# A change to a kernel

A Trainium2 kernel in raw Bass. Each change is traced through the code before it is run; then its result is given, and at the end why.

## The inputs

From the reference program:

~~~python
kernel_name = 'mk_sandwich_d1_jaxref_r4_83e46d'
_drawn_inputs = setup_inputs
def setup_inputs(seed: int=0):
    np.random.seed(seed)
    _w = jnp.asarray
    def _L0_attn_setup():
        import jax, jax.numpy as jnp
        import numpy as np
        D_MODEL = 256
        NUM_HEADS = 16
        HEAD_DIM = D_MODEL // NUM_HEADS
        key = jax.random.key(seed)
        ks = jax.random.split(key, 5)
        B, S = (1, 1024)
        scale = 0.02
        return {'x': jax.random.normal(ks[0], (B, S, D_MODEL), dtype=jnp.float32), 'w_q': jax.random.normal(ks[1], (D_MODEL, D_MODEL), dtype=jnp.float32) * scale, 'w_k': jax.random.normal(ks[2], (D_MODEL, D_MODEL), dtype=jnp.float32) * scale, 'w_v': jax.random.normal(ks[3], (D_MODEL, D_MODEL), dtype=jnp.float32) * scale, 'w_o': jax.random.normal(ks[4], (D_MODEL, D_MODEL), dtype=jnp.float32) * scale}
    _L0_attn_in = _L0_attn_setup()
    def _L0_ffn_setup():
        import jax, jax.numpy as jnp
        import numpy as np
        DIM = 256
        def _reference_tuple_inner(x, W_r, W_k, W_v, mu_r, mu_k):
            B, T, C = x.shape
            x_prev = jnp.concatenate([jnp.zeros((B, 1, C), x.dtype), x[:, :-1, :]], axis=1)
            xr = mu_r * x + (1.0 - mu_r) * x_prev
            xk = mu_k * x + (1.0 - mu_k) * x_prev
            r = jax.nn.sigmoid(jnp.einsum('btc,dc->btd', xr, W_r))
            k = jnp.einsum('btc,dc->btd', xk, W_k)
            k_act = jnp.square(jax.nn.relu(k))
            out = r * jnp.einsum('btc,dc->btd', k_act, W_v)
            new_state = x[:, -1, :]
            return (out, new_state)
        key = jax.random.key(seed)
        ks = jax.random.split(key, 6)
        B, T, C = (8, 512, DIM)
        x = jax.random.normal(ks[0], (B, T, C), dtype=jnp.float32)
        s = 1.0 / np.sqrt(C)
        W_r = jax.random.uniform(ks[1], (C, C), jnp.float32, -s, s)
        W_k = jax.random.uniform(ks[2], (C, C), jnp.float32, -s, s)
        W_v = jax.random.uniform(ks[3], (C, C), jnp.float32, -s, s)
        mu_r = jax.random.uniform(ks[4], (C,), jnp.float32)
        mu_k = jax.random.uniform(ks[5], (C,), jnp.float32)
        return {'x': x, 'W_r': W_r, 'W_k': W_k, 'W_v': W_v, 'mu_r': mu_r, 'mu_k': mu_k}
    _L0_ffn_in = _L0_ffn_setup()
    _d = {'L0_attn_x': _L0_attn_in['x'], 'L0_attn_w_q': _L0_attn_in['w_q'], 'L0_attn_w_k': _L0_attn_in['w_k'], 'L0_attn_w_v': _L0_attn_in['w_v'], 'L0_attn_w_o': _L0_attn_in['w_o'], 'L0_ffn_W_r': _L0_ffn_in['W_r'], 'L0_ffn_W_k': _L0_ffn_in['W_k'], 'L0_ffn_W_v': _L0_ffn_in['W_v'], 'L0_ffn_mu_r': _L0_ffn_in['mu_r'], 'L0_ffn_mu_k': _L0_ffn_in['mu_k']}
    _x0 = _d['L0_attn_x']
    _d['L0_attn_x'] = jax.random.normal(jax.random.fold_in(jax.random.key(seed), 1), (8, 1024, 256), dtype=_x0.dtype)
    del _x0
    return _d
def setup_inputs(seed=0):
    import zlib
    import numpy as np
    out = dict(_drawn_inputs(seed))
    spreads = {}
    factors = {}
    for name, (base, spread) in spreads.items():
        noise = np.random.default_rng([zlib.crc32(name.encode()), seed]).standard_normal(out[name].shape)
        drawn = base * np.exp(spread * noise) if base else spread * noise
        out[name] = jnp.asarray(drawn.astype(out[name].dtype))
    for name, factor in factors.items():
        out[name] = (out[name] * factor).astype(out[name].dtype)
    return out
~~~

## The kernel

This version passes the check below. Parts that the changes do not touch are left out, as marked.

~~~python
from contextlib import ExitStack
import itertools
import concourse.bass as bass
import numpy as np
from concourse import mybir
F32 = mybir.dt.float32
F32R = mybir.dt.float32r
I32 = mybir.dt.int32
ALU = mybir.AluOpType
ACT = mybir.ActivationFunctionType
AX = mybir.AxisListType
B, S, D, H = 8, 1024, 256, 16
EPS = 1e-5
SCALE = 0.25
RANGE = 40.0
TERMS = ((0, 0), (0, 1), (1, 0))
Q_RUNS = ((0, 0, 2), (2, 1, 1))
K_RUNS = ((0, 0, 1), (1, 0, 2))
ROWS, SHIFT = 50, 48
W_NAMES = ("wq", "wk", "wv", "wo", "wkf", "wvf", "wr")
UNITS = 2 * B
STEPS = 32 * UNITS
PAIRED = 12
# ... lines 24 to 26 left out
EVEN = "V3 T0 y0 y1 Q00 K00 T1 z Q01 K01 k0 k1 r0 r1 v0 v1"
ODD = "Q10 K10 y0 y1 Q11 K11 V0 z V1 V2 k0 k1 r0 r1 v0 v1"
FIRST = {2: "V2", 3: "K01", 4: "V3", 5: "Q10", 6: "K10", 7: "K11", 8: "Q01", 9: "Q11", 12: "T0", 18: "T1", 20: "Q00",
         22: "K00", 24: "Q01", 26: "K01"}
NEXT_TO_LAST = {2: "V3", 4: "y0", 6: "y1", 14: "z", 20: "k0", 22: "k1", 24: "r0", 26: "r1", 28: "v0", 30: "v1"}
# ... lines 32 to 38 stand in the diff
FIRST_SPREADS = {2: [(1, (0, 1), (0,))], 6: [(1, (1,), (1,))], 7: [(2, (0, 1), (0,))], 8: [(2, (1,), (1,))],
                 10: [(3, (0, 1), (0,)), (3, (1,), (1,))], 16: [(qd, (0,), (1,)) for qd in range(4)]}
def owner(word, u):
    if word[0] in "TQK" or word in ("V0", "V1", "V2"):
# ... lines 43 to 45 left out
    word, n = piece
# ... lines 47 to 50 left out
    return dict(k1=(i + 2,), v0=(i + 1,), v1=(i + 2,), T00=(i + 1,), T10=(i + 1,)).get(word, ())
# ... lines 52 to 65 left out
    for i, (u, word) in begins.items():
        if word[0] in "Tz" and len(word) < 3:
            turns[i:i + 2] = [(word + str(c), owner(word, u)) for c in range(2)]
    for i, (u, word) in begins.items():
# ... lines 70 to 72 left out
        at = [i] if i < 9 else [i, i + 1]
# ... lines 74 to 79 left out
        for stage, j in enumerate(quad_at(g)):
# ... lines 81 to 90 left out
        for stage, j in enumerate(later_at(end[0][0], i) if end else ()):
# ... lines 92 to 94 left out
HALVES, TURNS, ENDS, RESTS = plan()
# ... lines 96 to 99 left out
def banks():
    of, freed = {}, {}
    free = [(4 + k, None) for k in range(3)]
    def take(user, banks_free):
        of[user], freed[user] = banks_free.pop(0)
    def left(piece):
        return of[piece], ("bank", piece)
    for word in ALONE:
# ... lines 108 to 110 left out
        for word in ALONE_IN.get(i, ()):
            take((word, 0), free)
            free.append(left((word, 0)))
        half = HALVES[i][0]
# ... lines 115 to 121 left out
    fifth, free = free[0], free[1:]
    at = {0: ("exp", PAIRED, 0), 1: ("exp", PAIRED, 1), 2: ("exp", PAIRED, 2), 3: ("exp", PAIRED, 3), 4: fifth[1]}
    number = [0, 1, 2, 3, fifth[0]]
    def take_for(i, j):
        k = HEAD_BANKS[i % 2][j]
        of[i, j], freed[i, j], at[k] = number[k], at[k], ("exp", i, j)
    for i in range(PAIRED, STEPS, 2):
# ... lines 129 to 134 left out
        elif HALVES[i][0]:
            take(HALVES[i][0][0], free)
        for user in ahead_heads(i):
# ... lines 138 to 151 stand in the diff
        return self
# ... lines 153 to 157 left out
        self.at, self.values, self.counting = {}, {}, True
    def up(self, sem, *names, by=1):
        value = self.values[sem.name] = self.values.get(sem.name, 0) + by
        for name in names:
            assert self.counting or self.at[name] == (sem, value), name
            self.at[name] = (sem, value)
        return sem, by
# ... lines 165 to 168 left out
        self.engine, self.events, self.passed = engine, events, {}
    def wait_ge(self, *names):
        highest = {}
        for name in names:
            sem, value = self.events.of(name)
            if sem is not None and value > highest.get(sem.name, (None, 0))[1]:
                highest[sem.name] = sem, value
        for key, (sem, value) in highest.items():
            if value > self.passed.get(key, 0):
                self.passed[key] = value
                self.engine.wait_ge(sem, value)
def sandwich_kernel(nc, x, wpack, consts, out):
    with ExitStack() as ctx:
        def sb(name, shape, dt=F32):
            return ctx.enter_context(nc.sbuf_tensor(name, shape, dt))
        def sem(name):
            return ctx.enter_context(nc.semaphore(name))
        WH = sb("WH", [128, 7, 2, 256], F32R)
        WL = sb("WL", [128, 7, 2, 256], F32R)
# ... lines 188 to 193 stand in the diff
        xB = [sb(f"xB{i}", [128, 4, 256]) for i in range(2)]
        xnT = [sb(f"xnT{i}", [128, 2, 1024], F32R) for i in range(2)]
        A = sb("A", [128, 1024])
        Bf = [sb(f"B{i}", [128, 1024], F32R) for i in range(2)]
        C = [sb(f"C{i}", [128, 1024], F32R) for i in range(2)]
        Z = sb("Z", [128, 2, 516])
        CC = sb("CC", [128, 2, 16, 32])
        On = sb("On", [128, 512])
        T = [sb(f"T{i}", [128, 512]) for i in range(2)]
        cT = [sb(f"cT{i}", [128, 1024], F32R) for i in range(2)]
        parts = [[sb(f"p{i}{j}", [128, 512])[:, :] for j in range(2)] for i in range(2)]
        parts.append([Z[:, :, :].rearrange("p a b -> p (a b)")[:, j * 512:j * 512 + 512] for j in range(2)])
        scratch = [sb(f"scratch{i}", [128, 512]) for i in range(3)]
        QS = [sb(f"QS{i}", [128, 2, 1024], F32R) for i in range(4)]
        KS = [sb(f"KS{i}", [128, 2, 1024], F32R) for i in range(4)]
        PT = [sb(f"PT{i}", [128, 4, 512]) for i in range(3)]
        V = [sb(f"V{i}", [128, 8, 16, 17]) for i in range(2)]
# ... lines 211 to 215 left out
        mvh = sb("mvh", [128, 4, 2])
        veh = sb("veh", [128, 4])
        rsh = sb("rsh", [128, 4])
        rec = sb("rec", [128, 16])
        gsm = sb("gsm", [128, 8])
        carry = sb("carry", [128, 2])
        flag = sb("flag", [1, 1], I32)
        mx = sb("mx", [128, 16])
        top_hi, top_lo = sb("top_hi", [16, 128]), mask[0:16, :]
        scr = nc.dram_tensor("scr", [2, 16, 2, 16, 1024], F32, kind="Internal").ap()
# ... lines 226 to 237 stand in the diff
        pieces = [(word, 0) for word in ALONE]
        for i in range(STEPS):
# ... lines 240 to 245 left out
        pe_wrote, act_wrote, dve_wrote, pool_wrote = (sem(f"{n}_wrote") for n in ("pe", "act", "dve", "pool"))
        consts_in, wide_in = sem("consts_in"), sem("wide_in")
        weights_in = [sem(f"weights_in{i}") for i in range(4)]
        xa_in = [sem(f"xa_in{i}") for i in range(2)]
        xb_in = [sem(f"xb_in{i}") for i in range(2)]
        out_stored = [sem(f"out_stored{i}") for i in range(2)]
# ... lines 252 to 257 stand in the diff
        up = events.up
        def wait_all(e, names):
            for name in names:
                e.wait_ge(*events.of(name))
        def weights_here(w):
            return "weights_in", W_NAMES.index(w) // 2
        def part_of(piece):
            def buffer(p):
                return "QK".index(p[0][0]) if p[1] else SENT.index(p[0]) % 3
            mine = [p for p in pieces if p[0][0] in "QK" and buffer(p) == buffer(piece)]
            at = mine.index(piece)
            return buffer(piece), mine[at - 1] if at else None
        def in_quad(b, qd, i, n):
# ... lines 271 to 276 stand in the diff
            kind, at = word[0], [int(d) for d in word[1:]]
            name = dict(Q="wq", K="wk", V="wv", y="wo", k="wkf", r="wr", v="wvf").get(kind)
            w = None if name is None else W_NAMES.index(name)
            src = dict(Q=xnT, K=xnT, V=xnT, D=xnT, E=xnT, y=cT, k=C, r=Bf, v=C)[kind]
# ... lines 281 to 302 left out
        def tensor(e):
# ... lines 304 to 340 left out
            def alone(piece):
                if piece[0][0] in "Tz":
                    turn(piece)
                    return
                operands_here(piece)
                if freed[piece]:
                    p.wait_ge(freed[piece])
                for cols, still, moving, start, stop in moving_of(*piece)(rows_of(2)):
                    ins = e.matmul(PM[bank[piece]][:, cols], still, moving, start=start, stop=stop,
                                   skip_group_check=True)
                ins.then_inc(*up(pe_wrote, ("piece", piece)))
# ... lines 352 to 432 left out
            def period(i):
# ... lines 434 to 446 left out
                if ahead:
# ... lines 448 to 451 left out
                    for one in ahead[1:3]:
                        score(*one)
# ... lines 454 to 461 stand in the diff
                for t in range(2):
# ... lines 463 to 484 left out
            for i in range(PAIRED):
# ... lines 486 to 492 left out
                scores(i + 1, 1)
# ... lines 494 to 505 stand in the diff
                if i >= STEPS:
                    return
                j, k, at = numbers[0], numbers[-1], bank[i, numbers[0]]
# ... lines 509 to 518 left out
            def first(word):
# ... lines 520 to 538 left out
                elif word[0] == "V":
                    g, = at
                    p.wait_ge(("V_ones",))
                    e.activation(V[0][:, 2 * g:2 * g + 2, :, 0:16], m[:, :].rearrange("p (t h r) -> p t h r", t=2, h=16),
                                 ACT.Copy).then_inc(*up(act_wrote, ("bank", piece), ("V", 0, g)))
                else:
                    u, _ = part_of(piece)
                    e.activation(parts[u][0].bitcast(F32R), m[:, :], ACT.Copy).then_inc(*up(act_wrote, ("hi", piece)))
# ... lines 547 to 558 stand in the diff
                p.wait_ge(("values", 8 * g + 7), ("On_turned", g - 1) if g else ("warm", 5))
# ... lines 560 to 563 left out
            def last_outputs(g):
                for h in range(2):
                    x_ = slice(256 * h, 256 * h + 256)
# ... lines 567 to 591 left out
            for i in range(PAIRED, STEPS, 2):
# ... lines 593 to 599 left out
                for (word, n), stage in ENDS[i + 1]:
                    if word[0] == "r":
                        sigmoids(n, int(word[1]))
# ... lines 603 to 640 stand in the diff
            def note(*names):
                return up(dve_wrote, *names)
            def quiet():
                return up(dve_wrote, ("dve", next(named)))
            def ln1_stats(b, g):
                ts = range(4 * g, 4 * g + 4)
# ... lines 647 to 657 left out
            def lower(dst, whole, hi, wait, *names):
                p.wait_ge(wait)
                e.tensor_tensor(dst, whole, hi, ALU.subtract).then_inc(*note(*names))
# ... lines 661 to 666 left out
                    e.tensor_scalar(place(w), place(w), 0.5, None, ALU.mult).then_inc(*note(("halved",)))
# ... lines 668 to 690 left out
            def norm_stats(what, u, g, src, *waits):
                for t in range(2):
                    p.wait_ge(*waits)
                    e.bn_stats(sth[:, 2 * g + t, :], src(t)).then_inc(*note((what, "stats", u, g, t)))
                for t in range(2):
                    p.wait_ge((what, "stats", u, g, t))
                    e.bn_aggr(mvh[:, 2 * g + t, :], sth[:, 2 * g + t, :]).then_inc(*note((what, "mean", u, g, t)))
            def normed(what, u, g, t, dst, src, *waits):
                n = 2 * g + t
                p.wait_ge((what, "r", u, g), *waits)
                e.tensor_scalar(dst, src, mvh[:, n, 0:1], rsh[:, n:n + 1], ALU.subtract, ALU.mult) \
                    .then_inc(*note((what, u, g, t)))
# ... lines 703 to 714 left out
                    e.tensor_copy(On[:, :], m[:, :]).then_inc(*note(("bank", piece)))
# ... lines 716 to 775 left out
            def last_quad():
# ... lines 777 to 782 left out
                def divided(h):
# ... lines 784 to 789 left out
                    e.tensor_tensor(CC[:, 1, y, 16:32], view[:, :, 0:16], over, ALU.mult) \
                        .then_inc(*note(("last_CC", h)))
# ... lines 792 to 819 stand in the diff
                        p.wait_ge(("off_taken", u - 1, g))
                    e.tensor_tensor(gsm[:, ts], mvh[:, ts, 0], rsh[:, ts], ALU.mult).then_inc(*note(("off", u, g)))
                    for t in range(2):
                        n = 2 * g + t
# ... lines 824 to 831 stand in the diff
                        normed("xn2", u, g, t, At[:, 2 * g + t, :], xB[hf][:, 2 * g + t, :], *a_free(u))
                    up(dve_wrote, ("xn2", u, g), by=0)
# ... lines 834 to 838 left out
            def mixed(u, c, dst, col, wait, name, *more):
                p.wait_ge(wait, *more)
                e.scalar_tensor_tensor(out=dst, in0=scratch[(1 + 4 * u + c) % 3][:, :], scalar=mu[:, col + c:col + c + 1],
                                       in1=Z[:, c, 0:512], op0=ALU.mult, op1=ALU.add).then_inc(*note(name))
            def after_z(piece, stage):
# ... lines 844 to 856 stand in the diff
                        e.memset(Z[:, c, 0:1], 0.0).then_inc(*note(("Z0", u, c)))
# ... lines 858 to 867 stand in the diff
                elif stage < 3:
                    c, both = stage - 1, slice((stage - 1) * 512, stage * 512)
# ... lines 870 to 874 left out
                    e.tensor_copy(C[0][:, both], A[:, both]).then_inc(*note(("xk_hi", u, c)))
# ... lines 876 to 880 left out
                    e.tensor_copy(Bf[0][:, both], diff).then_inc(*note(("xr_hi", u, c)))
                    lower(Bf[1][:, both], diff, Bf[0][:, both].bitcast(F32), ("xr_hi", u, c), ("xr", u, c),
                          ("lent", 1 + 4 * u + c))
            def last_mix(u):
                both = [slice(0, 512), slice(512, 1024)]
# ... lines 886 to 926 stand in the diff
                (word, u), g = piece, int(piece[0][1])
                for n in (2 * g, 2 * g + 1):
                    p.wait_ge(("xn2", u, g), ("off", u, g))
                    e.tensor_scalar(xB[u % 2][:, n, :], xB[u % 2][:, n, :], gsm[:, n:n + 1], None, ALU.subtract) \
# ... lines 931 to 940 stand in the diff
                    norm_stats("v", u, g, lambda t: At[:, 2 * g + t, :], ("product", u, g))
# ... lines 942 to 951 stand in the diff
            e.memset(On[:, :], 1.0).then_inc(*note(("On", "ones")))
            e.memset(V[0][:, :, :, 16:17], 1.0).then_inc(*quiet())
            e.memset(V[1][:, :, :, 16:17], 1.0).then_inc(*note(("V_ones",)))
# ... lines 955 to 994 left out
            for i in range(STEPS):
# ... lines 996 to 1010 left out
                if hf == 1 and s in LN1_AT and b + 2 < B:
# ... lines 1012 to 1028 stand in the diff
                ts = slice(2 * g, 2 * g + 2)
                p.wait_ge((what, "mean", u, g, 1))
                e.tensor_scalar(veh[:, ts], mvh[:, ts, 1], EPS, None, ALU.add).then_inc(*up(pool_wrote, (what, "v", u, g)))
                p.wait_ge((what, "v", u, g))
                e.tensor_tensor(rsh[:, ts], veh[:, ts], half[:, 0:2], ALU.pow) \
                    .then_inc(*up(pool_wrote, (what, "r", u, g)))
# ... lines 1035 to 1063 left out
                    e.tensor_tensor(r, r, r, ALU.mult).then_inc(*up(pool_wrote, ("square", n, t)))
# ... lines 1065 to 1079 left out
            for i in range(STEPS):
                u, s = i // 32, i % 32
                b, hf = u // 2, u % 2
                for piece, stage in ENDS[i] + RESTS[i]:
                    after(piece, stage)
                if u == 0 and s in (4, 6):
# ... lines 1086 to 1094 stand in the diff
            lately = {0: [], 1: []}
# ... lines 1096 to 1161 left out
            for i in range(STEPS):
# ... lines 1163 to 1171 left out
                for (word, n), stage in RESTS[i]:
                    if word == "v1" and stage == 1:
# ... lines 1174 to 1179 stand in the diff
                if b + 2 < B and (hf, s) == (0, 20):
# ... lines 1181 to 1194 left out
        for engine in (tensor, scalar, vector, gpsimd, sync):
            engine(Blank())
        events.counting, events.values = False, {}
# ... lines 1198 to 1203 left out
def kernel(**inputs):
# ... lines 1205 to 1208 left out
    def rows(a, order=_np.arange(256)):
# ... lines 1210 to 1218 left out
    wpack = _np.ascontiguousarray(_np.concatenate(packed + mus + wide, axis=1))
    consts = _np.concatenate([(p[:, None] == p[None, :]), (p[:, None] // 16 == p[None, :] // 16)],
                             axis=1).astype(_np.float32)
    arrays = {"x_dram": _np.ascontiguousarray(inputs["L0_attn_x"]), "w_dram": wpack, "c_dram": consts}
    nc = _bacc.Bacc("TRN2", target_bir_lowering=False, num_devices=1, dynamic_dma_scratch_size=256)
    args = [nc.dram_tensor(n, a.shape, _mybir.dt.from_np(a.dtype), kind="ExternalInput").ap()
# ... lines 1225 to 1229 left out
~~~

## The check

Each version is built for the chip and then run in the instruction-level simulator with its race detector on. The run must end, and the outputs must be finite and agree with the reference within bounds. A version can fail by a data race, a semaphore race, a deadlock, NaN or inf, wrong values, a read of memory that it has not written, or a refusal by the build. The simulator fills memory that was never written with NaN and refuses most reads of bytes that still belong to an earlier tile. The race detector takes semaphore waits and drains, with what follows from them, as order. Queue order serves between TensorE's matmuls and transposes, except in the row-tile case below; on another engine it does not order a compute instruction's write after an earlier compute instruction's read, whatever the distance. It also counts as data races, when nothing orders them, two engines on one PSUM bank and 32-partition quadrant, reads included; two matmuls from different row tiles of one tiling mode into one bank and quadrant; and two Pool instructions in which different Q7 cores both read or both write the same 16 partitions, the cores being counted from each operand's start partition. A wait on an engine's compute instruction covers its earlier compute instructions. Most reads of SBUF or PSUM bytes last written under another tensor's name are refused, padding included.

## Change 1, to the kernel above

~~~diff
--- before.py
+++ after.py
@@ -32,7 +32,7 @@
 LAST = {4: "y0", 6: "y1", 12: "z", 16: "k0", 18: "k1", 20: "r0", 22: "r1", 24: "v0", 26: "v1"}
 ALONE = ("T00", "T01", "D00", "E00", "T10", "D10", "T11", "E10", "V0", "E01", "E11")
 ALONE_IN = {0: ("V1", "Q00"), 1: ("K00",)}
-TAIL = ("y0", "y1", "z0", "z1", "k0", "k1", "r0", "r1", "v0", "v1")
+TAIL = ("y0", "z00", "z01", "k00", "k01", "r0", "v0", "y1", "z10", "z11", "k10", "k11", "r1", "v1")
 SENT = ("Q00", "K00", "K01", "Q10", "K10", "K11", "Q01", "Q11")
 LN1_AT = (3, 5, 26, 28)
 SPREAD_AT = (12, 18, 26)
@@ -138,14 +138,16 @@
             take_for(*user)
         if not TURNS[i]:
             free += [left(piece) for piece, _ in ENDS[i + 1]]
-    of[TAIL[0], UNITS - 1], freed[TAIL[0], UNITS - 1] = number[4], at[4]
-    for word in TAIL:
-        if word != TAIL[0]:
-            take((word, UNITS - 1), free)
-        if word == "z0":
-            free += [left((f"y{t}", UNITS - 1)) for t in range(2)]
-        if word[0] != "y":
-            free.append(left((word, UNITS - 1)))
+    u = UNITS - 1
+    of["y0", u], freed["y0", u] = number[4], at[4]
+    take(("y1", u), free)
+    for word, k in (("z00", 0), ("z01", 1), ("z10", 3)):
+        of[word, u], freed[word, u] = k, at[k]
+    take(("z11", u), free)
+    of["k01", u], freed["k01", u] = 2, at[2]
+    of["k11", u], freed["k11", u] = 7, ("last_On", 1)
+    for word, before in (("k00", "y0"), ("k10", "y1"), ("r0", "z00"), ("v0", "z01"), ("r1", "z10"), ("v1", "z11")):
+        of[word, u], freed[word, u] = left((before, u))
     return of, freed
 class Blank:
     def same(self, *args, **named):
@@ -188,6 +190,7 @@
         ident = sb("ident", [128, 128])
         mask = sb("mask", [128, 128])
         mu = sb("mu", [128, 4])
+        others = sb("others", [128, 4])
         ones = sb("ones", [128, 1])
         half = sb("half", [128, 8])
         xA = sb("xA", [128, 8, 256])
@@ -226,12 +229,13 @@
         PB = ctx.enter_context(nc.psum_tensor("M", [128, 7, 512], F32))
         PO = ctx.enter_context(nc.psum_tensor("O", [128, 512], F32))
         PS = [PB[:, 2 * i:2 * i + 2, :] for i in range(2)]
-        PM = [PB[:, k, :] for k in range(7)]
+        PM = [*(PB[:, k, :] for k in range(7)), PO[:, :]]
         At = A[:, :].rearrange("p (t c) -> p t c", t=4)
         xb_flat = [xB[i][:, :, :].rearrange("p t c -> p (t c)") for i in range(2)]
         wide = CC[:, :, :, :].rearrange("p m y r -> p (m y r)")
-        idle = xA[:, 0:2, :].rearrange("p t c -> p (t c)")
         m0, m1 = PS[0][:, 0, 0:256], PS[0][:, 1, 0:256]
+        whole, acts, gates = (X[:, :, :].rearrange("p a b -> p (a b)") for X in (xA, PT[0], PT[1]))
+        mixes = V[0][:, :, :, :].rearrange("p t h r -> p (t h r)")[:, 0:2048]
         gram = scratch[0][:, 0:256]
         heads = [(b, qd, hf, kt) for b in range(B) for hf in range(2) for qd in range(4) for kt in range(8)]
         bank, freed = banks()
@@ -252,6 +256,7 @@
         quad_in = [sem(f"quad_in{i}") for i in range(4)]
         first_in = [sem(f"first_in{i}") for i in range(10)]
         rows_in, rows0_in = sem("rows_in"), sem("rows0_in")
+        whole_in = sem("whole_in")
         part_stored = [sem(f"part_stored{i}") for i in range(3)]
         top_pe, top_dve, top_sp = sem("top_pe"), sem("top_dve"), sem("top_sp")
         events = Events()
@@ -271,6 +276,12 @@
             if b == qd == 0 and not (i == 0 and n == 1):
                 return [("direct", i, p, n) for p in range(2)]
             return [("in_quad", b, qd, i, n)]
+        def whole_of(w, c, cols=slice(0, 256)):
+            at = 512 * (W_NAMES.index(w) - 3) + 256 * c
+            return whole[:, at + cols.start:at + cols.stop]
+        def group(buffer, second, g, c=None, t=None):
+            at = 1024 * second + 512 * g + (0 if c is None else 256 * c) + (0 if t is None else 128 * t)
+            return buffer[:, at:at + (512 if c is None else 256 if t is None else 128)]
         def rows_of(a):
             return slice(64 * a, 64 * a + 64) if a < 2 else slice(0, 128)
         def moving_of(word, n):
@@ -454,8 +465,78 @@
                 halves()
                 for one in ahead[3:5]:
                     score(*one)
+                if not ahead:
+                    tail_y_begins(0)
                 values(i)
                 values(i + 1)
+            u = UNITS - 1
+            def tail_y_begins(g):
+                piece, w = (f"y{g}", u), W_NAMES.index("wo")
+                p.wait_ge(("cT", u, 0, 0), ("cT", u, 0, 1), ("parted", "wo"))
+                if freed[piece]:
+                    p.wait_ge(freed[piece])
+                for t in range(2):
+                    tokens = slice((2 * g + t) * 128, (2 * g + t) * 128 + 128)
+                    for k, (i, j) in enumerate(TERMS):
+                        ins = e.matmul(PM[bank[piece]][:, 256 * t:256 * t + 256], cT[i][:, tokens], (WH, WL)[j][:, w, 0, :],
+                                       start=(t == 0 and k == 0), stop=False, skip_group_check=True)
+                ins.then_inc(*up(pe_wrote, ("half", piece)))
+            def tail_y(g):
+                piece = (f"y{g}", u)
+                p.wait_ge(("last_T", g), ("whole",))
+                for t in range(2):
+                    at = 256 * g + 128 * t
+                    ins = e.matmul(PM[bank[piece]][:, 256 * t:256 * t + 256], T[1][:, at:at + 128], whole_of("wo", 1),
+                                   start=False, stop=True, skip_group_check=True)
+                ins.then_inc(*up(pe_wrote, ("piece", piece)))
+            def tail_z(g):
+                for c in range(2):
+                    piece = (f"z{g}{c}", u)
+                    m = PM[bank[piece]]
+                    if freed[piece]:
+                        p.wait_ge(freed[piece])
+                    if g == 0:
+                        p.wait_ge(("carry", u - 1, c), ("consts",))
+                        e.matmul(m[:, 0:1], ident[:, :], carry[:, c:c + 1], start=True, stop=True) \
+                            .then_inc(*up(pe_wrote, ("before", u, g, c)))
+                    else:
+                        p.wait_ge(("xn2", u, 0, 1))
+                        e.matmul(m[:, 0:1], At[:, 1, c * 128:c * 128 + 128], ident[:, 127:128], start=True, stop=True) \
+                            .then_inc(*up(pe_wrote, ("before", u, g, c)))
+                for t in range(2):
+                    for c in range(2):
+                        piece = (f"z{g}{c}", u)
+                        p.wait_ge(("xn2", u, g, t))
+                        e.transpose(PM[bank[piece]][:, 1 + 128 * t:129 + 128 * t],
+                                    At[:, 2 * g + t, c * 128:c * 128 + 128], ident[:, :]) \
+                            .then_inc(*up(pe_wrote, *([("piece", piece)] if t else [("z_first", piece)])))
+            def tail_k(g):
+                for mt in range(2):
+                    piece = (f"k{g}{mt}", u)
+                    p.wait_ge(freed[piece])
+                    for c in range(2):
+                        p.wait_ge(("xk", u, g, c))
+                        e.matmul(PM[bank[piece]][:, 0:256],
+                                 whole_of("wkf", c, slice(128 * mt, 128 * mt + 128)), group(mixes, 0, g, c),
+                                 start=(c == 0), stop=(c == 1)) \
+                            .then_inc(*up(pe_wrote, ("piece" if c else "k_first", piece)))
+            def tail_gate(word, g):
+                piece = (f"{word}{g}", u)
+                p.wait_ge(freed[piece])
+                if word == "r":
+                    p.wait_ge(("xr", u, g, 0), ("xr", u, g, 1))
+                else:
+                    p.wait_ge(("kact", u, g, 0), ("kact", u, g, 1), ("halved", "whole"))
+                for t in range(2):
+                    for c in range(2):
+                        rows = group(mixes, 1, g, c, t) if word == "r" else group(acts, 0, g, c, t)
+                        ins = e.matmul(PM[bank[piece]][:, 256 * t:256 * t + 256], rows,
+                                       whole_of("wr" if word == "r" else "wvf", c), start=(c == 0), stop=(c == 1))
+                ins.then_inc(*up(pe_wrote, ("piece", piece)))
+            def fill(n):
+                for k in range(n):
+                    p.wait_ge(*[("exp", STEPS - n_, j) for n_ in (1, 2) for j in range(4)], ("whole",))
+                    e.matmul(PS[1][:, 0, :], ident[:, :], whole[:, 0:512], start=True, stop=True)
             warmed = itertools.count()
             warm(3)
             for n, m in ((0, m0), (1, m1)):
@@ -494,12 +575,21 @@
                 values(i)
             for i in range(PAIRED, STEPS, 2):
                 period(i)
-            for fillers, words in ((3, ("y0", "y1")), (8, ("z0", "z1")), (5, TAIL[4:])):
-                for k in range(fillers):
-                    p.wait_ge(*[("exp", STEPS - n, j) for n in (1, 2) for j in range(4)], ("xn", B - 1, 0))
-                    e.matmul(PS[1][:, 0, :], ident[:, :], idle, start=True, stop=True)
-                for word in words:
-                    alone((word, UNITS - 1))
+            tail_y_begins(1)
+            fill(2)
+            tail_y(0)
+            fill(1)
+            tail_y(1)
+            fill(8)
+            tail_z(0)
+            fill(1)
+            tail_k(0)
+            tail_z(1)
+            tail_gate("r", 0)
+            tail_k(1)
+            tail_gate("v", 0)
+            tail_gate("r", 1)
+            tail_gate("v", 1)
         def scalar(e):
             p = Program(e, events)
             def exponentials(i, *numbers):
@@ -547,12 +637,8 @@
             def sigmoids(u, g):
                 piece = (f"r{g}", u)
                 p.wait_ge(("piece", piece))
-                if u == UNITS - 1:
-                    p.wait_ge(("values", STEPS - 1))
-                    sg = PT[0][:, g, :]
-                else:
-                    p.wait_ge(("mixed", u, 0), ("mixed", u, 1), ("carry", u, 0), ("carry", u, 1))
-                    sg = Z[:, :, :].rearrange("p a b -> p (a b)")[:, g * 512:g * 512 + 512]
+                p.wait_ge(("mixed", u, 0), ("mixed", u, 1), ("carry", u, 0), ("carry", u, 1))
+                sg = Z[:, :, :].rearrange("p a b -> p (a b)")[:, g * 512:g * 512 + 512]
                 e.activation(sg, PM[bank[piece]][:, :], ACT.Tanh, scale=0.5) \
                     .then_inc(*up(act_wrote, ("bank", piece), ("sig", u, g)))
             def outputs(g):
@@ -603,38 +689,39 @@
                 exponentials(i + 2, 2, 3)
                 exponentials(i + 3, 1)
             last_outputs(STEPS // 8 - 1)
-            u, tail = UNITS - 1, UNITS * 8
-            for h in range(2):
-                to = slice(512 + 256 * h, 768 + 256 * h)
-                p.wait_ge(("last_T", h), ("piece", ("y1", u - 1)))
-                e.activation(cT[0][:, to], T[1][:, 256 * h:256 * h + 256], ACT.Copy) \
-                    .then_inc(*up(act_wrote, ("last_cT_hi", h)))
-            for c in range(2):
-                piece = (f"z{c}", u)
-                p.wait_ge(("piece", piece), ("product", u - 1, 1))
-                e.activation(Z[:, c, 1:513], PM[bank[piece]][:, :], ACT.Copy) \
-                    .then_inc(*up(act_wrote, ("bank", piece), ("Z", u, c)))
-            for t in range(2):
-                cols = slice(512 * t, 512 * t + 512)
-                p.wait_ge(("sum_k", u, t), ("piece", ("v1", u - 1)))
-                e.activation(C[0][:, cols], A[:, cols], ACT.Copy).then_inc(*up(act_wrote, ("xk_hi", u, t)))
-            for t in range(2):
-                cols = slice(512 * t, 512 * t + 512)
-                p.wait_ge(("mixed", u, t), ("piece", ("r1", u - 1)))
-                e.activation(Bf[0][:, cols], scratch[(1 + 4 * u + t) % 3][:, :], ACT.Copy) \
-                    .then_inc(*up(act_wrote, ("xr_hi", u, t)))
-            for t in range(2):
-                piece, n = (f"k{t}", u), 1 + 4 * u + 2 + t
-                p.wait_ge(("piece", piece), ("lent", n - 3))
-                e.activation(scratch[n % 3][:, :], PM[bank[piece]][:, :], ACT.Relu) \
-                    .then_inc(*up(act_wrote, ("bank", piece), ("relu", u, t)))
-            for t in range(2):
-                cols = slice(512 * t, 512 * t + 512)
-                p.wait_ge(("square", u, t), ("piece", ("k1", u)))
-                e.activation(C[0][:, cols], scratch[(1 + 4 * u + 2 + t) % 3][:, :], ACT.Copy) \
-                    .then_inc(*up(act_wrote, ("kact_hi", u, t)))
-            for g in range(2):
-                sigmoids(u, g)
+            u = UNITS - 1
+            def scaled(name, col, g):
+                for c in range(2):
+                    piece = (f"z{g}{c}", u)
+                    p.wait_ge(("piece", piece), ("consts",), *([("xk", u, g, c)] if name == "r" else []))
+                    e.activation(group(mixes, name == "r", g, c), PM[bank[piece]][:, 1:257], ACT.Identity,
+                                 scale=mu[:, col + c:col + c + 1]).then_inc(*up(act_wrote, ("scaled", name, g, c)))
+            def tail_sigmoids(g):
+                piece = (f"r{g}", u)
+                p.wait_ge(("piece", piece))
+                e.activation(group(gates, 0, g), PM[bank[piece]][:, :], ACT.Tanh, scale=-0.5) \
+                    .then_inc(*up(act_wrote, ("sig", u, g)))
+            def centred(g):
+                for t in range(2):
+                    n = 2 * g + t
+                    p.wait_ge(("v", "mean", u, g, t))
+                    e.activation(group(gates, 1, g, t), group(acts, 1, g, t), ACT.Identity, scale=-1.0, bias=mvh[:, n, 0:1]) \
+                        .then_inc(*up(act_wrote, ("centred", g, t)))
+            def tail_relu(g):
+                for mt in range(2):
+                    p.wait_ge(("piece", (f"k{g}{mt}", u)))
+                    e.activation(group(acts, 0, g, mt), PM[bank[f"k{g}{mt}", u]][:, 0:256], ACT.Relu) \
+                        .then_inc(*up(act_wrote, ("relu", u, g, mt)))
+            scaled("k", 2, 0)
+            scaled("r", 0, 0)
+            tail_relu(0)
+            scaled("k", 2, 1)
+            scaled("r", 0, 1)
+            tail_relu(1)
+            tail_sigmoids(0)
+            centred(0)
+            tail_sigmoids(1)
+            centred(1)
         def vector(e):
             p = Program(e, events)
             named = itertools.count()
@@ -792,28 +879,21 @@
                     p.wait_ge(("last_CC", h))
                     e.transpose(at[:, x_], CC[:, 1, y, :].rearrange("p y r -> p (y r)")) \
                         .then_inc(*note(("last_T", h)))
-                def rest(h):
-                    x_, to = slice(256 * h, 256 * h + 256), slice(512 + 256 * h, 768 + 256 * h)
-                    lower(cT[1][:, to], at[:, x_], cT[0][:, to].bitcast(F32), ("last_cT_hi", h), ("cT", UNITS - 1, 1, h))
                 turned(0)
                 divided(0)
                 turned(1)
-                rest(0)
                 divided(1)
-                rest(1)
             def a_free(u):
                 return [("added", u - 1, 1)] if u else []
             def after_y(piece, stage):
                 (word, u), g = piece, int(piece[0][1])
-                hf, m, ts = u % 2, PM[bank[piece]], slice(2 * g, 2 * g + 2)
-                copy, here = A[:, 512 * g:512 * g + 512], ("piece", piece)
-                if stage == 0 and u < UNITS - 1:
+                hf, ts = u % 2, slice(2 * g, 2 * g + 2)
+                m = A[:, 512 * g:512 * g + 512]
+                if stage == 0:
                     p.wait_ge(("piece", piece), *a_free(u))
-                    e.tensor_copy(copy, m[:, :]).then_inc(*note(("bank", piece)))
-                if u < UNITS - 1:
-                    m, here = copy, ("bank", piece)
+                    e.tensor_copy(m, PM[bank[piece]][:, :]).then_inc(*note(("bank", piece)))
                 if stage == 0:
-                    norm_stats("y", u, g, lambda t: m[:, t * 256:t * 256 + 256], here)
+                    norm_stats("y", u, g, lambda t: m[:, t * 256:t * 256 + 256], ("bank", piece))
                 elif stage == 1:
                     p.wait_ge(("y", "r", u, g), ("y", "mean", u, g, 1))
                     if u:
@@ -824,8 +904,7 @@
                         p.wait_ge(("y", "r", u, g), ("xB", u), ("off", u, g))
                         e.scalar_tensor_tensor(out=xB[hf][:, n, :], in0=m[:, t * 256:t * 256 + 256],
                                                scalar=rsh[:, n:n + 1], in1=xB[hf][:, n, :], op0=ALU.mult, op1=ALU.add) \
-                            .then_inc(*note(*([("bank", piece)] if t and u == UNITS - 1 else []),
-                                            *([("with_y", u, g)] if t else [("with_y_first", u, g)])))
+                            .then_inc(*note(("with_y", u, g) if t else ("with_y_first", u, g)))
                     norm_stats("xn2", u, g, lambda t: xB[hf][:, 2 * g + t, :], ("with_y", u, g))
                 else:
                     for t in range(2):
@@ -844,13 +923,12 @@
                 (word, u), c = piece, int(piece[0][1])
                 m = PM[bank[piece]]
                 if stage == 0:
-                    if u < UNITS - 1:
-                        p.wait_ge(("piece", piece))
-                        if u:
-                            p.wait_ge(("product", u - 1, 1))
-                        else:
-                            p.wait_ge(*[("stored", (w, 0)) for w in SENT if SENT.index(w) % 3 == 2][-1:])
-                        e.tensor_copy(Z[:, c, 1:513], m[:, :]).then_inc(*note(("bank", piece), ("Z", u, c)))
+                    p.wait_ge(("piece", piece))
+                    if u:
+                        p.wait_ge(("product", u - 1, 1))
+                    else:
+                        p.wait_ge(*[("stored", (w, 0)) for w in SENT if SENT.index(w) % 3 == 2][-1:])
+                    e.tensor_copy(Z[:, c, 1:513], m[:, :]).then_inc(*note(("bank", piece), ("Z", u, c)))
                     if u % 2 == 0:
                         if u:
                             p.wait_ge(("product", u - 1, 1))
@@ -858,10 +936,9 @@
                     else:
                         p.wait_ge(("carry", u - 1, c))
                         e.tensor_copy(Z[:, c, 0:1], carry[:, c:c + 1]).then_inc(*note(("Z0", u, c)))
-                    if u < UNITS - 1:
-                        p.wait_ge(("Z", u, c), ("Z0", u, c))
-                        e.tensor_copy(carry[:, c:c + 1], Z[:, c, 512:513]).then_inc(*note(("carry", u, c)))
-                    if u >= UNITS - 2:
+                    p.wait_ge(("Z", u, c), ("Z0", u, c))
+                    e.tensor_copy(carry[:, c:c + 1], Z[:, c, 512:513]).then_inc(*note(("carry", u, c)))
+                    if u == UNITS - 2:
                         difference(u, c)
                         if c:
                             last_mix(u)
@@ -886,41 +963,31 @@
                 diff = [scratch[(1 + 4 * u + t) % 3][:, :] for t in range(2)]
                 for t in range(2):
                     mixed(u, t, A[:, both[t]], 2, ("difference", u, t), ("sum_k", u, t), ("piece", ("z1", u)))
-                if u < UNITS - 1:
-                    for t in range(2):
-                        p.wait_ge(("sum_k", u, t), ("piece", ("v1", u - 1)))
-                        e.tensor_copy(C[0][:, both[t]], A[:, both[t]]).then_inc(*note(("xk_hi", u, t)))
+                for t in range(2):
+                    p.wait_ge(("sum_k", u, t), ("piece", ("v1", u - 1)))
+                    e.tensor_copy(C[0][:, both[t]], A[:, both[t]]).then_inc(*note(("xk_hi", u, t)))
                 for t in range(2):
                     lower(C[1][:, both[t]], A[:, both[t]], C[0][:, both[t]].bitcast(F32), ("xk_hi", u, t), ("xk", u, t))
                 for t in range(2):
                     mixed(u, t, diff[t], 0, ("sum_k", u, t), ("mixed", u, t))
-                if u < UNITS - 1:
-                    for t in range(2):
-                        p.wait_ge(("mixed", u, t), ("piece", ("r1", u - 1)))
-                        e.tensor_copy(Bf[0][:, both[t]], diff[t]).then_inc(*note(("xr_hi", u, t)))
+                for t in range(2):
+                    p.wait_ge(("mixed", u, t), ("piece", ("r1", u - 1)))
+                    e.tensor_copy(Bf[0][:, both[t]], diff[t]).then_inc(*note(("xr_hi", u, t)))
                 for t in range(2):
                     lower(Bf[1][:, both[t]], diff[t], Bf[0][:, both[t]].bitcast(F32), ("xr_hi", u, t), ("xr", u, t),
                           ("lent", 1 + 4 * u + t))
-            def squared(u, t):
-                r = scratch[(1 + 4 * u + 2 + t) % 3][:, :]
-                p.wait_ge(("relu", u, t))
-                e.tensor_tensor(r, r, r, ALU.mult).then_inc(*note(("square", u, t)))
             def after_k(piece, stage):
                 (word, u), t = piece, int(piece[0][1])
                 n = 1 + 4 * u + 2 + t
                 if stage == 0:
-                    if u == UNITS - 1:
-                        squared(u, t)
-                        return
                     p.wait_ge(("piece", piece), ("lent", n - 3))
                     e.tensor_scalar(scratch[n % 3][:, :], PM[bank[piece]][:, :], 0.0, None, ALU.max) \
                         .then_inc(*note(("bank", piece), ("relu", u, t)))
                     return
                 for t in range(2):
                     r, cols = scratch[(1 + 4 * u + 2 + t) % 3][:, :], slice(512 * t, 512 * t + 512)
-                    if u < UNITS - 1:
-                        p.wait_ge(("square", u, t), ("piece", piece))
-                        e.tensor_copy(C[0][:, cols], r).then_inc(*note(("kact_hi", u, t)))
+                    p.wait_ge(("square", u, t), ("piece", piece))
+                    e.tensor_copy(C[0][:, cols], r).then_inc(*note(("kact_hi", u, t)))
                     lower(C[1][:, cols], r, C[0][:, cols].bitcast(F32), ("kact_hi", u, t), ("kact", u, t),
                           ("lent", 1 + 4 * u + 2 + t))
             def after_r(piece, stage):
@@ -931,10 +998,9 @@
                         .then_inc(*note(*([("off_taken", u, g)] if n % 2 else [("off_first", u, g)])))
             def after_v(piece, stage):
                 (word, u), g = piece, int(piece[0][1])
-                hf, ts, cols = u % 2, slice(2 * g, 2 * g + 2), slice(512 * g, 512 * g + 512)
+                cols = slice(512 * g, 512 * g + 512)
                 if stage == 0:
-                    sg = PT[0][:, g, :] if u == UNITS - 1 else \
-                        Z[:, :, :].rearrange("p a b -> p (a b)")[:, g * 512:g * 512 + 512]
+                    sg = Z[:, :, :].rearrange("p a b -> p (a b)")[:, g * 512:g * 512 + 512]
                     p.wait_ge(("piece", piece), ("sig", u, g), ("xk", u, 0), ("xk", u, 1))
                     e.scalar_tensor_tensor(out=A[:, cols], in0=sg, scalar=1.0, in1=PM[bank[piece]][:, :], op0=ALU.add,
                                            op1=ALU.mult).then_inc(*note(("bank", piece), ("product", u, g)))
@@ -942,10 +1008,6 @@
                     return
                 for t in range(2):
                     normed("v", u, g, t, At[:, 2 * g + t, :], At[:, 2 * g + t, :])
-                if u == UNITS - 1:
-                    p.wait_ge(("v", u, g, 1), ("off_taken", u, g))
-                    e.tensor_tensor(xB[hf][:, ts, :], xB[hf][:, ts, :], At[:, ts, :], ALU.add) \
-                        .then_inc(*note(("added", u, g)))
             after = dict(T=after_T, Q=after_QK, K=after_QK, V=after_V, q=after_quad, y=after_y, z=after_z, k=after_k,
                          r=after_r, v=after_v)
             flags = []
@@ -1012,17 +1074,72 @@
                     k = LN1_AT.index(s)
                     (ln1_stats, ln1_norm)[k % 2](b + 2, k // 2)
             u = UNITS - 1
+            def tail_stats(what, g, src, *waits):
+                ts = slice(2 * g, 2 * g + 2)
+                norm_stats(what, u, g, src, *waits)
+                p.wait_ge((what, "mean", u, g, 1))
+                e.tensor_scalar(veh[:, ts], mvh[:, ts, 1], EPS, None, ALU.add).then_inc(*note((what, "v", u, g)))
+            def tail_y_stats(g):
+                tail_stats("y", g, lambda t: PM[bank[f"y{g}", u]][:, 256 * t:256 * t + 256], ("piece", (f"y{g}", u)))
+            def tail_y_added(g):
+                piece, ts = (f"y{g}", u), slice(2 * g, 2 * g + 2)
+                p.wait_ge(("y", "r", u, g), ("off_taken", u - 1, g))
+                e.tensor_tensor(gsm[:, ts], mvh[:, ts, 0], rsh[:, ts], ALU.mult).then_inc(*note(("off", u, g)))
+                for t in range(2):
+                    n = 2 * g + t
+                    p.wait_ge(("xB", u))
+                    e.scalar_tensor_tensor(out=xB[1][:, n, :], in0=PM[bank[piece]][:, t * 256:t * 256 + 256],
+                                           scalar=rsh[:, n:n + 1], in1=xB[1][:, n, :], op0=ALU.mult, op1=ALU.add) \
+                        .then_inc(*note(*([("bank", piece), ("with_y", u, g)] if t else [("with_y_first", u, g)])))
+                p.wait_ge(("off", u, g))
+                tail_stats("xn2", g, lambda t: xB[1][:, 2 * g + t, :], ("with_y", u, g))
+            def tail_normed(g):
+                for t in range(2):
+                    normed("xn2", u, g, t, At[:, 2 * g + t, :], xB[1][:, 2 * g + t, :], *a_free(u))
+            def tail_mixed(name, col, g):
+                for c in range(2):
+                    piece, to = (f"z{g}{c}", u), group(mixes, name == "r", g, c)
+                    p.wait_ge(("scaled", name, g, c), ("others",))
+                    e.scalar_tensor_tensor(out=to, in0=PM[bank[piece]][:, 0:256], scalar=others[:, col + c:col + c + 1],
+                                           in1=to, op0=ALU.mult, op1=ALU.add) \
+                        .then_inc(*note(("x" + name, u, g, c), *([("bank", piece)] if name == "r" else [])))
+            def tail_k_act(g):
+                for mt in range(2):
+                    k = group(acts, 0, g, mt)
+                    p.wait_ge(("relu", u, g, mt))
+                    e.tensor_tensor(k, k, k, ALU.mult).then_inc(*note(("kact", u, g, mt)))
+            def tail_product(g):
+                to = group(acts, 1, g)
+                p.wait_ge(("piece", (f"v{g}", u)), ("sig", u, g))
+                e.scalar_tensor_tensor(out=to, in0=group(gates, 0, g), scalar=1.0, in1=PM[bank[f"v{g}", u]][:, :],
+                                       op0=ALU.subtract, op1=ALU.mult).then_inc(*note(("product", u, g)))
+                tail_stats("v", g, lambda t: group(acts, 1, g, t), ("product", u, g))
+            def tail_added(g):
+                for t in range(2):
+                    n = 2 * g + t
+                    p.wait_ge(("v", "r", u, g), ("centred", g, t), ("off_taken", u, g))
+                    e.scalar_tensor_tensor(out=xB[1][:, n, :], in0=group(gates, 1, g, t), scalar=rsh[:, n:n + 1],
+                                           in1=xB[1][:, n, :], op0=ALU.mult, op1=ALU.add) \
+                        .then_inc(*note(("added", u, g) if t else ("added_first", u, g)))
+            p.wait_ge(("consts",))
+            e.tensor_scalar(others[:, :], mu[:, :], -1.0, 1.0, ALU.mult, ALU.add).then_inc(*note(("others",)))
             last_quad()
-            for stage in range(3):
-                for word in ("y0", "y1"):
-                    after_y((word, u), stage)
-            for word in ("z0", "z1", "k0", "k1"):
-                after[word[0]]((word, u), 0)
-            after_k(("k1", u), 1)
-            for word in ("r0", "r1", "v0", "v1"):
-                after[word[0]]((word, u), 0)
-            for word in ("v0", "v1"):
-                after_v((word, u), 1)
+            tail_y_stats(0)
+            tail_y_stats(1)
+            tail_y_added(0)
+            tail_y_added(1)
+            tail_normed(0)
+            tail_mixed("k", 2, 0)
+            tail_normed(1)
+            tail_mixed("r", 0, 0)
+            tail_k_act(0)
+            tail_mixed("k", 2, 1)
+            tail_mixed("r", 0, 1)
+            tail_k_act(1)
+            tail_product(0)
+            tail_added(0)
+            tail_product(1)
+            tail_added(1)
         def gpsimd(e):
             p = Program(e, events)
             def rsqrt(what, u, g):
@@ -1086,9 +1203,27 @@
                     ln1_rsqrt(1, s // 2 - 2)
                 if hf == 1 and s in LN1_AT[::2] and b + 2 < B:
                     ln1_rsqrt(b + 2, LN1_AT.index(s) // 2)
-            for what in ("y", "xn2", "v"):
-                for g in range(2):
-                    rsqrt(what, UNITS - 1, g)
+            u = UNITS - 1
+            def tail_rsqrt(what, g):
+                ts = slice(2 * g, 2 * g + 2)
+                p.wait_ge((what, "v", u, g))
+                e.tensor_tensor(rsh[:, ts], veh[:, ts], half[:, 0:2], ALU.pow).then_inc(*up(pool_wrote, (what, "r", u, g)))
+            def off_taken(g):
+                for n in (2 * g, 2 * g + 1):
+                    p.wait_ge(("xn2", u, g, 1), ("off", u, g))
+                    e.tensor_scalar(xB[1][:, n, :], xB[1][:, n, :], gsm[:, n:n + 1], None, ALU.subtract) \
+                        .then_inc(*up(pool_wrote, ("off_taken" if n % 2 else "off_first", u, g)))
+            p.wait_ge(("whole",))
+            e.tensor_scalar(whole[:, 1024:1536], whole[:, 1024:1536], 0.5, None, ALU.mult) \
+                .then_inc(*up(pool_wrote, ("halved", "whole")))
+            tail_rsqrt("y", 0)
+            tail_rsqrt("y", 1)
+            tail_rsqrt("xn2", 0)
+            tail_rsqrt("xn2", 1)
+            off_taken(0)
+            off_taken(1)
+            tail_rsqrt("v", 0)
+            tail_rsqrt("v", 1)
         def sync(e):
             p = Program(e, events)
             flags = []
@@ -1174,6 +1309,9 @@
                         p.wait_ge(("added", n, 0), ("added", n, 1))
                         e.dma_start(out[n // 2, n % 2 * 512:n % 2 * 512 + 512, :].rearrange("(t p) c -> p t c", p=128),
                                     xB[n % 2][:, :, :]).then_inc(*up(out_stored[n % 2], ("out", n), by=16))
+                if i == STEPS - 16:
+                    p.wait_ge(("piece", ("T11", B - 1)))
+                    e.dma_start(whole, wpack[:, 1536:3584]).then_inc(*up(whole_in, ("whole",), by=16))
                 if u == 0:
                     for work in FIRST_SPREADS.get(s, ()):
                         spread(0, *work, first.pop())
~~~

### Trace

1. The diff, in order.
- `TAIL` gets 14 words. `banks()` places the tail by hand: y0 in `number[4]`, y1 and z11 from `free`, z00/z01/z10 in banks 0/1/3, k01 in 2, k11 in 7, and k00, k10, r, v in banks left by y and z.
- New `others` [128,4]; `PM` gains `PO` as bank 7; views `whole` (xA), `acts` (PT[0]), `gates` (PT[1]), `mixes` (V[0]) replace `idle`; new semaphore `whole_in`; helpers `whole_of`, `group`.
- TensorE: `tail_y_begins`, `tail_y`, `tail_z`, `tail_k`, `tail_gate`, `fill`.
- ScalarE: the last cT/Z/hi copies are replaced by `scaled`, `tail_relu`, `tail_sigmoids`, `centred`.
- VectorE: last-unit branches leave `after_*`; `tail_*` functions are added.
- Pool: `tail_rsqrt`, `off_taken`, and halving of `whole[:, 1024:1536]`.
- Sync: a DMA into `whole` at step 496.

2. Does `group(acts, 1, g, t)` index wrongly? The fourth positional parameter is `c`, so the result is 1024+512g+256t, 256 wide: a token tile of channels, as stats and `centred` want. `group(mixes, 1, g, c, t)` is 1024+512g+256c+128t, 128 wide; its last start is 1024+512+256+128=1920, end 2048. V[0] has 8·16·17=2176 columns. In bounds.

3. `whole_of`: wo starts at 0, wkf 512, wvf 1024, wr 1536. The DMA takes `wpack[:, 1536:3584]`, 2048 columns, and 3·512=1536 is where index 3 starts if `packed` follows `W_NAMES`; the packing lines are left out. Pool halves 1024:1536, which is wvf, and `tail_gate("v")` waits for `("halved", "whole")`. `fill` reads only 0:512, so it does not touch the halved bytes.

4. May the DMA overwrite xA at step 496? It waits for `("piece", ("T11", B - 1))`. The T words stand in `EVEN`, T1 after T0 and c=1 last, and batch 7's transposes must precede its Q and K, hence unit 12. That wait covers TensorE's earlier reads, and through them the normalising writes. The old late reader, `idle`, is gone. All readers of `whole` wait for `("whole",)` directly or through TensorE order. Closed.

5. Banks by hand. Old `TAIL` popped y1 and z0 from `free` before anything was appended, so two entries exist for y1 and z11. `fill` writes `PS[1][:, 0, :]`, bank 2, and the last `fill(1)` precedes `tail_k(0)`, which puts k01 there; queue order serves between them. Bank 2's exp readers are waited. z00=0, z01=1 and z10=3 wait for their `at[k]`. k11 waits for `("last_On", 1)`; that increment lies in left-out lines, though `xk` also follows `last_T` through VectorE.

6. The y accumulation. For t=0, k=0 `start=True` clears the bank's bits; t=1 finds them clear and overwrites, as the Trainium skill's PSUM page describes. Later `start=False` matmuls add chunk 1 from `T[1]` and `whole_of("wo", 1)`. `fill` goes to another bank, so no bit of y is cleared. Old `to = 512+256h` confirms that `T[1]` columns 256h.. are chunk 1's tokens. `tail_y_begins(0)` needs only chunk 0 of cT and an exp, neither of which needs `values(510)`: PT rotates by three, so step 511's buffer needs only values(508). No cycle there.

7. Shift of tokens. z00 column 0 is ident.T @ carry, the value before the unit. z10 column 0 is `At[:, 1, ...]` times `ident[:, 127:128]`, token 255. Transposes fill 1:129 and 129:257. `scaled` reads 1:257 times mu; `tail_mixed` adds 0:256 times 1-mu. This equals mu·x+(1-mu)·x_prev. `carry` of unit 14 is still noted by the now unconditional copy in `after_z`.

8. Could ScalarE and VectorE meet in a z bank? scaled k(c) comes before mixed k(c), through `("scaled", ...)`; scaled r(c) waits for `("xk", u, g, c)`; mixed r(c) waits for scaled r. The four reads of one bank form a chain. r0 then waits for `("bank", z00)`, noted by the mixed r. v0, r1 and v1 do likewise. k00 waits for y0's last read at t=1. Relu and tanh banks are read by ScalarE alone, v banks by VectorE alone.

9. Signs. tanh(-x/2) minus 1 is -(tanh(x/2)+1), so `acts` holds minus the product. `centred` computes -P+mean(P), the product minus its mean; variance is unchanged. Then times rsh plus xB is right, with wvf halved once. xn2's stats are taken before the subtraction of `gsm`, and the later subtraction is the y mean term, as before.

10. Small buffers on VectorE.
- xn2's `bn_aggr` overwrites mvh that the `off` multiply reads: `p.wait_ge(("off", u, g))` stands between.
- sth is closed by the mean wait in `tail_stats`.
- VectorE now writes veh, which Pool read: for y, VectorE has waited for `("v", "r", 14, g)`; for xn2, `("y", "r")`; for v, `("xn2", "r")`.
- Pool's rsh write waits for a `"v"` event that follows every VectorE reader of the old rsh.
- mvh for v is written after `("piece", v)`, whose chain through kact covers `normed`. `gsm` waits for `off_taken` of unit 14.

11. Reused large buffers. ScalarE's write to V[0] waits for piece z, behind TensorE's reads for batch 6; batch 7 uses V[1]. PT[0] and PT[1] are overwritten after k and r pieces, behind values(510) and (511). Writers and readers use the same tensor names. xB: Pool's `off_taken` waits for `("xn2", u, g, 1)`, after normed's reads of both tiles; `tail_added` waits for `off_taken`.

12. Cycle check. TensorE: z0, k0, z1, r0, k1, v0, r1, v1. VectorE: normed0, mix k0, normed1, mix r0, kact0, mix k1, mix r1, kact1, product0, added0, product1. ScalarE: k0, r0, relu0, k1, r1, relu1, sig0, centred0, sig1. z1 needs normed1, earlier than mix r0; mix k1 needs scaled k1, after relu0, which needs k0 only; product0 needs v0 and sig0; sig1 follows centred0, which needs product0 only. Pool's `off_taken` needs only xn2 and off. No loop.

13. Names in the two passes. `("xk", u, g, c)` has four fields against the older three; `("halved", "whole")` differs from `("halved",)`; none of the last unit's names is noted twice in printed code. `mu` for ScalarE is ordered by the `("consts",)` wait in `scaled`; VectorE already used it. Pool operands are SBUF only, and each VectorE instruction has one PSUM tensor. `others` adds 16 bytes per partition.

14. Weighing. No fault follows from the printed lines. The riskiest new access is the DMA over xA with its later matmul readers, closed by the T11 wait and `("whole",)`; next is the shared read of z banks, closed by `("xk", u, g, c)`. What is left is unseen: the packing order and a few names. The forecast is that the version passes.

Verdict before the run: it passes the check (chance of passing: 84 in 100).

### Result

The version passed the check. It also gave the right result on a Trainium2 chip.

## Why change 1 passed

A near version failed with a data race:

~~~text
RaceCondition: Single-core race (core 0)
READ(xA) without proper synchronization with prior op WRITE(xA) that updates whole_in to 16, but this READ only waited on whole_in >= 0. The prior op is SDMA packets on HWDGE queue of SP (qSPDynamicHW) engines 0,1,2,3,4,5,6,7,8,9,10,11,12,13,14,15 (#472 on engine 0).
Prior Instruction I-1740 :  SP DMACopy out=[dt.float32@xA_set:[[2048, 128], [1, 2048]]] in=[dt.float32@w_dram_set+1536:[[4612, 128], [1, 2048]]] queue=qSPDynamicHW mode=Copy oob_is_err=True cce_op=AluOpType.bypass single_packet=False ant_dge_precooked=True  update:S[whole_in]+=16
[cut]
~~~

From that version to this one:

~~~diff
--- before.py
+++ after.py
@@ -234,5 +234,4 @@
         xb_flat = [xB[i][:, :, :].rearrange("p t c -> p (t c)") for i in range(2)]
         wide = CC[:, :, :, :].rearrange("p m y r -> p (m y r)")
-        idle = xA[:, 0:2, :].rearrange("p t c -> p (t c)")
         m0, m1 = PS[0][:, 0, 0:256], PS[0][:, 1, 0:256]
         whole, acts, gates = (X[:, :, :].rearrange("p a b -> p (a b)") for X in (xA, PT[0], PT[1]))
@@ -481,5 +480,5 @@
                     for k, (i, j) in enumerate(TERMS):
                         ins = e.matmul(PM[bank[piece]][:, 256 * t:256 * t + 256], cT[i][:, tokens], (WH, WL)[j][:, w, 0, :],
-                                       start=(k == 0), stop=False, skip_group_check=True)
+                                       start=(t == 0 and k == 0), stop=False, skip_group_check=True)
                 ins.then_inc(*up(pe_wrote, ("half", piece)))
             def tail_y(g):
@@ -537,6 +536,6 @@
             def fill(n):
                 for k in range(n):
-                    p.wait_ge(*[("exp", STEPS - n_, j) for n_ in (1, 2) for j in range(4)], ("xn", B - 1, 0))
-                    e.matmul(PS[1][:, 0, :], ident[:, :], idle, start=True, stop=True)
+                    p.wait_ge(*[("exp", STEPS - n_, j) for n_ in (1, 2) for j in range(4)], ("whole",))
+                    e.matmul(PS[1][:, 0, :], ident[:, :], whole[:, 0:512], start=True, stop=True)
             warmed = itertools.count()
             warm(3)
~~~

The easiest place to break was the reuse of `xA`: sync loads 2048 columns of weights into `whole`, a view of `xA`, while TensorE still issues filler matmuls.

In the passing version `fill` waits for `("whole",)` and multiplies by `whole[:, 0:512]`, so even `fill(2)`, issued before `tail_y(0)` makes its own `("whole",)` wait, follows the load. On the other side the load waits for `("piece", ("T11", B - 1))`, behind the last transposes of batch 7.

The near version's `fill` read `idle`, the first 512 columns of `xA`, after a wait for the exp events and `("xn", B - 1, 0)` only. That event orders the read after the normalising write, not against the load. The message gives this: a READ(xA) that "only waited on whole_in >= 0" against the DMACopy I-1740 that updates `whole_in` to 16. The reader is cut off. It is likely a matmul of `fill(2)`, since later fillers stand behind the wait in `tail_y(0)`.

The two versions also differ in the `start` flag of `tail_y_begins`, which has no part in the reported race. With `start=(k == 0)` the group for t=1 clears the bank's bits again, so the later `start=False` matmul of `tail_y` would overwrite the partial sum of t=0 instead of adding to it. The near run's message does not report that second fault.

The deciding rule comes from the message: a read of DMA-written bytes must be ordered after that DMA, here by a wait on its semaphore. The Trainium skill's DMA page agrees that only the full 16 means all data has landed.

The trace in hindsight. The forecast was right. Step 4 decided it: the T11 wait before the load, and "All readers of `whole` wait for `("whole",)` directly or through TensorE order", with "The old late reader, `idle`, is gone". It did not single out `fill(2)` as the reader that most needs the direct wait. Step 6 rightly checked the `start` flag, the other line in which the near version differs. Step 3 rested on the left-out packing of `wpack`; the right values settle it, and the row length 4612 in the message fits 7·512+4+1024. Step 5 rested on the left-out increment of `("last_On", 1)`, and step 13 on unseen names; the passing run settles both. The numbers in steps 2 (2048 of 2176 columns), 5 (bank 2) and 6 (508 and 511 share a buffer of three) recount correctly.

To carry over. When a dead buffer is reloaded by a DMA, list every remaining reader of any view of it, warm-up or filler matmuls included, and check that each is ordered after the load's full semaphore count, directly or through other waits, or is ordered before the load starts.
